# A change to a kernel

A Trainium2 kernel in raw Bass. Each change is traced through the code before it is run; then its result is given, and at the end why.

## The inputs

The reference program's inputs, by name, type and shape:

~~~text
x: float32 [64, 32, 512]
cond_128: float32 [64, 128]
fside_S_0: float32 [32]
L0_cond_W0: float32 [128, 128]
L0_cond_b0: float32 [128]
L0_cond_W1: float32 [128, 128]
L0_cond_b1: float32 [128]
L0_cond_W2: float32 [128, 8]
L0_cond_b2: float32 [8]
L0_cond_weight: float32 [8, 32, 32, 1]
L0_cond_bias_k: float32 [8, 32]
L0_ffn_W_gate: float16 [1792, 512]
L0_ffn_W_up: float16 [1792, 512]
L0_ffn_W_down: float16 [512, 1792]
L1_cond_weight: float32 [32, 8, 9]
L1_cond_c_weight: float32 [32, 128]
L1_ffn_W_base: float32 [512, 512]
L1_ffn_b_base: float32 [512]
L1_ffn_W_router: float32 [8, 512]
L1_ffn_A_stack: float32 [8, 16, 512]
L1_ffn_B_stack: float32 [8, 512, 16]
L2_cond_W0: float32 [128, 128]
L2_cond_b0: float32 [128]
L2_cond_W1: float32 [128, 128]
L2_cond_b1: float32 [128]
L2_cond_W2: float32 [128, 8]
L2_cond_b2: float32 [8]
L2_cond_weight: float32 [8, 32, 32, 1]
L2_cond_bias_k: float32 [8, 32]
L2_ffn_router_weight: float32 [64, 512]
L2_ffn_router_bias: float32 [64]
L2_ffn_expert_bias: float32 [64, 512]
L3_cond_W0: float32 [128, 128]
L3_cond_b0: float32 [128]
L3_cond_W1: float32 [128, 128]
L3_cond_b1: float32 [128]
L3_cond_W2: float32 [128, 8]
L3_cond_b2: float32 [8]
L3_cond_weight: float32 [8, 32, 32, 1]
L3_cond_bias_k: float32 [8, 32]
L3_ffn_weight: float32 [512, 512]
L3_ffn_bias: float32 [512]
L3_ffn_gate_w: float32 [8, 512]
L3_ffn_in_channel_scale: float32 [8, 512]
L3_ffn_out_channel_scale: float32 [8, 512]
~~~

## The kernel

This version passes the check below. Parts that the changes do not touch are left out, as marked.

~~~python
from contextlib import ExitStack
import concourse.bass as bass
from concourse import mybir
F32 = mybir.dt.float32
F32R = mybir.dt.float32r
ALU = mybir.AluOpType
ACT = mybir.ActivationFunctionType
AX = mybir.AxisListType.X
P = 128
D = 512
S = D // P
ROWS = 32
NB = 64
TB = P // ROWS
NT = NB // TB
GT = 4
G = NT // GT
GB = GT * TB
TOK = GT * P
K = 8
# ... lines 21 to 26 left out
E2 = 64
LOWEST = -3.0e38
E3 = 8
NPAD = 96
QUAD = 32
TAPS, PAD = 9, 4
# ... lines 33 to 37 left out
def build(nc, A, out):
    ctx = ExitStack()
    with ctx:
        def sb(name, shape, dt=F32):
            return ctx.enter_context(nc.sbuf_tensor(name, shape, dt))
        def sem(name):
            return ctx.enter_context(nc.semaphore(name))
        def views(t, *widths):
            at, out = 0, []
# ... lines 47 to 50 left out
        x_all = sb("x_all", [P, NT, D])
        xs = sb("xs", [P, GT, D])
        cT = sb("cT", [P, S, TOK])
        with ExitStack() as first:
            cS = [first.enter_context(nc.sbuf_tensor(f"cS{n}", [P, GT, D], F32)) for n in range(2)]
        c_hi = sb("c_hi", [P, S, TOK], F32R)
        c_lo = sb("c_lo", [P, S, TOK], F32R)
        with ExitStack() as first:
            def sb0(name, dt):
                return first.enter_context(nc.sbuf_tensor(name, [P, 2, TOK], dt))
# ... lines 61 to 63 left out
        agg = sb("agg", [P, 3, NT, ROWS])
# ... lines 65 to 83 left out
        wk, kbias, bmask, ident, cwT = views(pack_c, 3 * K * ROWS, 3 * ROWS, TB, P, ROWS)
# ... lines 85 to 94 left out
        stat = sb("stat", [P, 4, GT])
# ... lines 96 to 99 left out
        lg = sb("lg", [P, GT, E2])
# ... lines 101 to 104 left out
        with ExitStack() as first:
            def sb1(name, shape):
                return first.enter_context(nc.sbuf_tensor(name, shape, F32))
            war = sb1("war", [P, S, AR])
            wbase = sb1("wbase", [P, S, D])
            wlb = sb1("wlb", [P, D])
            bbase = sb1("bbase", [P, D])
            hm = sb1("hm", [P, GT, P])
# ... lines 113 to 119 stand in the diff
        lgT = lgT2[:, 0:P]
# ... lines 121 to 127 stand in the diff
        outc3 = sb("outc3", [P, D])
        rcat = sb("rcat", [P, GT, P])
        sgn = sb("sgn", [P, S, D], F32R)
# ... lines 131 to 136 stand in the diff
        bias_dram = nc.dram_tensor("bias_dram", (NB, 4, ROWS), F32).ap()
        ps = ctx.enter_context(nc.psum_tensor("ps", [P, 8, 512], F32))
        def bank(i):
            return ps[:, i, :]
# ... lines 141 to 143 left out
        blk_odd = prod[:].rearrange("p j k o -> p (j k o)")[:, 0:TOK].rearrange("p (j n) -> p j n", j=GT)
        bias_odd = prod[:].rearrange("p j k o -> p (j k o)")[:, TOK:2 * TOK]
        def bias_of(l, g):
            return bias_odd if l == 3 and g % 2 else bias_bc[:]
        def bias_ready(l, g):
            if l < 3:
                return s_bias_bc[l], 16 * (g + 1)
# ... lines 151 to 167 stand in the diff
        s_pack_b = sem("s_pack_b")
        s_pack_c = sem("s_pack_c")
# ... lines 170 to 179 left out
        s_weights23 = sem("s_weights23")
# ... lines 181 to 201 left out
        s_blk = [sem(f"s_blk{i}") for i in range(4)]
        s_cond_mm = [sem(f"s_cond_mm{i}") for i in range(4)]
        s_cT = [sem(f"s_cT{i}") for i in range(4)]
        s_product = [sem(f"s_product{i}") for i in range(4)]
        s_x_new = [sem(f"s_x_new{i}") for i in range(4)]
# ... lines 207 to 220 left out
        s_hmT = sem("s_hmT")
        s_base_bias = sem("s_base_bias")
# ... lines 223 to 228 left out
        s_share = sem("s_share")
        s_expert_rows = sem("s_expert_rows")
        s_wcat_turned = sem("s_wcat_turned")
        s_wT2 = sem("s_wT2")
        s_bias3_even = sem("s_bias3_even")
        s_bias3_odd = sem("s_bias3_odd")
# ... lines 235 to 248 stand in the diff
        s_logits3 = sem("s_logits3")
        s_shifted3 = sem("s_shifted3")
        s_exp3 = sem("s_exp3")
# ... lines 252 to 264 left out
        s_out = sem("s_out")
# ... lines 266 to 272 stand in the diff
        LOWS = (0, 2, 3, 1)
        def chunk_of(t, s):
# ... lines 275 to 296 stand in the diff
        STG = 16 * Q * DT
# ... lines 298 to 300 left out
        def _(sp):
# ... lines 302 to 306 left out
            sp.dma_start(xs[:], xd[:, 0:GT, :]).then_inc(s_staged[0], 16)
            def bias(l, g):
                if l == 3 and g == 0:
                    sp.wait_ge(s_cT[1], G * S)
# ... lines 311 to 313 left out
                elif l == 3:
                    sp.wait_ge(s_cT[3], (g - 1) * S)
                elif l > 0 or g > 0:
                    before, done = (l, g * S) if g else (l - 1, G * S)
                    sp.wait_ge(s_cT[before], done)
                src = bias_dram[g * GB:(g + 1) * GB, l, :].unsqueeze(0).broadcast_to([P, GB, ROWS])
                dst = bias_of(l, g).rearrange("p (b o) -> p b o", o=ROWS)
                sp.dma_start(dst, src).then_inc(bias_ready(l, g)[0], 16)
            def regroup(g):
                for r in range(2):
                    sp.wait_ge(s_y[r], 16 * 2 * (g + 1))
                if g:
                    sp.wait_ge(s_cond_mm[1], g * Q)
                for dt in range(DT):
                    at = 2 - (dt + 1) // 2
                    for q in range(Q):
                        src = y_dram[(dt + 1) % 2, g * GB:(g + 1) * GB, q * P // Q:(q + 1) * P // Q, :]
                        sp.dma_start(stg[dt * ROWS:(dt + 1) * ROWS, q, :, at:at + WIN],
                                     src.rearrange("b p c -> p b c")).then_inc(s_staged[1], 16)
            def put_back(g):
                for j in range(g * GT, (g + 1) * GT):
                    sp.wait_ge(s_parted, j + 1)
# ... lines 336 to 351 stand in the diff
            sp.dma_start(bias_dram, btab[:]).then_inc(s_bias_dram, 16)
            sp.wait_ge(s_bias_dram, 16)
            sp.wait_ge(s_slice[M - 1], 16)
            sp.dma_start(x_all[:], xd).then_inc(s_x, 16)
# ... lines 356 to 364 left out
            for g in range(1, G):
                bias(0, g)
                sp.wait_ge(s_cond_mm[0], g * S)
                sp.dma_start(xs[:], xd[:, g * GT:(g + 1) * GT, :]).then_inc(s_staged[0], 16)
# ... lines 369 to 374 left out
            for n in range(4):
                at, h, to = n * ROWS, n // 2, n % 2
# ... lines 377 to 415 left out
        def _(pool):
# ... lines 417 to 436 left out
            def block_diagonal(l, g):
# ... lines 438 to 444 left out
                dst = blk_of(l, g)
# ... lines 446 to 496 left out
            def base_bias(g):
                for j in range(g * GT, (g + 1) * GT):
                    pool.tensor_tensor(x_all[:, j, :], x_all[:, j, :], bbase[:], ALU.add).then_inc(s_base_bias, 1)
            pool.wait_ge(s_weights1, LOADS1)
            pool.wait_ge(s_parted, NT - GT)
# ... lines 502 to 505 left out
            pool.wait_ge(s_parted, NT)
            base_bias(G - 1)
            pool.wait_ge(s_weights23, LOADS23)
            pool.wait_ge(s_w_hi, 3)
            half = P // 2
            pool.wait_ge(s_base_bias, NT)
            for n, (w, src) in enumerate(((in_w, inc3), (out_w, outc3))):
# ... lines 513 to 515 left out
                pool.wait_ge(s_y[r], 16 * 2 * G)
# ... lines 517 to 528 stand in the diff
                    xg = x_all[:, NT - GT + j, :]
                    pool.tensor_tensor(xg, xg, t1[:, j], ALU.add).then_inc(s_x_new[2], 1)
            def split_x(g):
                hi, lo = halves(g)
                for s in POOL_LOWS:
                    pool.wait_ge(s_scaled_hi, S * g + s + 1)
                    pool.tensor_tensor(lo[:, s], cT3(g)[:, s], hi[:, s].bitcast(F32), ALU.subtract).then_inc(s_scaled_lo_pool, 1)
            def bias_3(g):
                pool.wait_ge(s_cond_mm[3], S * (g + 1))
                pool.dma_start(x_all[:, g * GT:(g + 1) * GT, :], A["bias3"].unsqueeze(1).broadcast_to([P, GT, D]),
                               accum_op=ALU.add).then_inc(s_bias3[g], 16)
            def finish_3(g, js):
                pool.wait_ge(s_bias3[g], 16)
                for j in js:
                    pool.wait_ge(s_rescaled, g * GT + j + 1)
                    xg = x_all[:, g * GT + j, :]
                    pool.tensor_tensor(xg, xg, t1[:, j], ALU.add).then_inc(s_x_new[3], 1)
# ... lines 546 to 561 left out
        def _(pe):
            def mm(o, l, r, start=True, stop=True):
                return pe.matmul(o, l, r, start=start, stop=stop)
            def cols(j):
                return slice(j * P, (j + 1) * P)
# ... lines 567 to 570 left out
            for i in range(3):
                pe.wait_ge(s_gelu, i + 1)
                mm(bank(3 + i)[:, 0:NB], net_w1[:, i * HID:(i + 1) * HID], h1[:, i]).then_inc(s_mlp, 1)
            for i in range(3):
                pe.wait_ge(s_gelu, 3 + i + 1)
                mm(bank(6)[0:NB, i * K:(i + 1) * K], h2[:, i], net_w2[:, i * K:(i + 1) * K]).then_inc(s_mlp, 1)
# ... lines 577 to 580 left out
            mm(bank(3)[:, 0:NT * K], selrep, att_m[:, 0]).then_inc(s_att_spread, 1)
            pe.wait_ge(s_pack_c, 16)
            pe.transpose(bank(0)[:, 0:NB], att_m[:, 0], ident[0:NB, 0:NB]).then_inc(s_att_turned, 1)
            pe.wait_ge(s_att, 9)
            mm(bank(2)[:, 0:NT * K], strip2[:].rearrange("b c o -> b (c o)"), att_m[:, 1])
            mm(bank(2)[:, NT * K:2 * NT * K], selrep, att_m[:, 2]).then_inc(s_att_spread, 1)
            for i in (1, 2):
                ins = pe.transpose(bank(1)[:, (i - 1) * NB:i * NB], att_m[:, i], ident[0:NB, 0:NB])
            ins.then_inc(s_att_turned, 1)
            pe.wait_ge(s_terms, 1)
            mm(bank(0), ones[:], terms).then_inc(s_bias0, 1)
            def nothing():
                pass
            def cond_chunk(l, g, s, b):
                for j in range(GT):
# ... lines 596 to 604 stand in the diff
                for s, b in enumerate(banks):
                    before[s]()
                    cond_chunk(l, g, s, b)
            def gate_up(g, m):
# ... lines 609 to 618 left out
                if m == 0:
                    for s in range(S):
                        pe.wait_ge(s_c_hi, S * g + s + 1)
                        product(0, c_hi, s)
                        if s == 0:
                            pe.wait_ge(s_cT[0], S * g + 2)
# ... lines 625 to 669 left out
            for ready, js in ((s_blk_half, (0, 1)), (s_blk[0], (2, 3))):
                pe.wait_ge(ready, 1)
                for s in range(S):
                    for j in js:
                        ins = mm(bank(4 + s)[:, cols(j)], xs[:, j, cols(s)], blk[:, j])
                    if 3 in js:
                        ins.then_inc(s_cond_mm[0], 1)
# ... lines 677 to 687 left out
            def lora_a_router(g):
                pe.wait_ge(s_weights1, LOADS1)
                pe.wait_ge(s_cT[1], GT * g + GT)
                for j in range(GT):
                    for s in range(S):
                        ins = mm(bank(4 + j)[:, 0:AR], cT[:, s, cols(j)], war[:, s], s == 0, s == S - 1)
                ins.then_inc(s_lora_a, 1)
            def base(g, js, chunks=range(S)):
                for j in js:
                    for s in chunks:
                        mm(bank(j), cT[:, s, cols(j)], wbase[:, s], s == 0, False)
            def turn_hm(g, b):
# ... lines 700 to 708 stand in the diff
                pe.wait_ge(s_hm, g + 1)
# ... lines 710 to 713 left out
                conv(g + 1, Q - 1)
# ... lines 715 to 742 stand in the diff
                        ins = mm(bank(4)[h * E2:(h + 1) * E2, 0:2 * P], wr2[:, s, 0:E2], c[:, h], s == 0, s == S - 1)
                ins.then_inc(s_router2, 1)
            def turn_logits2(g):
                pe.wait_ge(s_lgT2, g + 1)
                for a in range(2):
                    ins = pe.transpose(bank(4)[:, (2 + a) * P:(3 + a) * P], lgT2[:, cols(a)], ident)
                ins.then_inc(s_logits2, 1)
# ... lines 750 to 829 stand in the diff
                    pe.wait_ge(s_osc, GT * g + j + 1)
                passes = [(part, s) for s in chunks for part in (hi, lo)]
                if j == 0:
                    passes = [(hi, s) for s in chunks] + [(lo, s) for s in LOWS]
                for part, s in passes:
                    if j == 0 and part is hi:
                        pe.wait_ge(s_scaled_hi, S * g + s + 1)
                    if j == 0 and part is lo:
                        pe.wait_ge(*low_written(g, s, s_scaled_lo_pool, s_scaled_lo_dve))
                    first, last = s == 0 and part is hi, s == (S - 1 if j else LOWS[-1]) and part is lo
                    ins = mm(bank(j), part[:, s, cols(j)], sgn[:, s], first, last)
                if last:
                    ins.then_inc(s_product[3], 1)
            def turn_routing(g):
                pe.wait_ge(s_rcat, g + 1)
                for j in range(GT):
                    ins = pe.transpose(routing_bank(g)[:, cols(j)], rcat[:, j], ident)
                ins.then_inc(s_rcat_turned, 1)
# ... lines 848 to 858 stand in the diff
                        pe.wait_ge(s_rescaled, GT * (g - 1) + j + 1)
                    mm(bank(j), wT[:, cols(j)], out_w[:]).then_inc(s_out_scale, 1)
            def cond3(g, second):
                free = [(lambda s=s: pe.wait_ge(s_scaled, S * (g - 1) + s + 1)) for s in POOL_LOWS]
                free += [(lambda s=s: pe.wait_ge(s_scaled_lo_dve, 2 * (g - 1) + s + 1)) for s in range(2)]
                cond(3, g, UPPER, [free[0], free[1], lambda: (second(), free[2]()), free[3]])
            lora_a_router(0)
            pe.wait_ge(s_x_new[0], G * GT)
# ... lines 867 to 869 left out
            for g in range(G - 1):
# ... lines 871 to 898 stand in the diff
                    sign_product(g, 1, (1, 2))
                    turn_logits3(g + 1)
# ... lines 901 to 911 stand in the diff
                else:
                    sign_product(g + 1, 0)
                    out_scales(g + 1, (3,))
            for j in range(1, GT - 1):
                sign_product(G - 1, j)
            pe.wait_ge(s_osc, NT)
            for h, n in enumerate(HALVES):
# ... lines 919 to 922 left out
                ins.then_inc(s_product[3], 1)
        @block.scalar
        def _(act):
            def copy(o, i):
                return act.activation(o, i, ACT.Copy)
# ... lines 928 to 931 left out
            for n, dst in enumerate((h1, h2)):
                for i in range(3):
                    at = 3 * n + i
# ... lines 935 to 952 left out
            def layer0(g, more):
                for m in range(M):
# ... lines 955 to 958 left out
                    copy(h_hi[:, m % 2], hff[:, m % 2]).then_inc(s_h_hi, 1)
# ... lines 960 to 963 left out
            copy(btab[:].rearrange("b l o -> b (l o)"), bank(1)[0:NB, 0:4 * ROWS]).then_inc(s_btab, 1)
            copy(biasN, bank(1)[:, P:P + NT]).then_inc(s_biasN, 1)
# ... lines 966 to 968 left out
            def exp(s_ready, s_done, g, width, to=ex):
                act.wait_ge(s_ready, g + 1)
                act.activation(to[:, :, 0:width], lg[:, :, 0:width], ACT.Exp).then_inc(s_done, 1)
            for g in range(G):
                exp(s_shifted1, s_exp1, g, E1)
                act.wait_ge(s_hm_turned, g + 1)
                copy(hmT[:], bank(4 if g < G - 1 else 3)).then_inc(s_hmT, 1)
                if g == 2:
                    act.wait_ge(s_weights23, LOADS23)
                    act.wait_ge(s_product[0], G * GT)
# ... lines 979 to 1037 stand in the diff
                act.wait_ge(s_rcat_turned, g + 1)
                copy(wT[:], routing_bank(g)).then_inc(s_wT3, 1)
                def high(n):
                    act.wait_ge(s_scaled, S * g + n + 1)
                    copy(halves(g)[0][:, n], chunk_of(cT3(g), n)).then_inc(s_scaled_hi, 1)
                def out_scale(j):
                    act.wait_ge(s_out_scale, GT * g + j + 1)
                    copy(osc[:, j], bank(j)).then_inc(s_osc, 1)
# ... lines 1046 to 1052 left out
                for n in range(1, S):
                    high(n)
# ... lines 1055 to 1061 stand in the diff
                return dve.tensor_tensor(o, a, b, op)
            dve.memset(scrap[:], 0.0).then_inc(s_set, 1)
# ... lines 1064 to 1067 left out
            tt(flat, bank(6)[0:NB, 0:3 * K], b2, ALU.add).then_inc(s_att, 1)
# ... lines 1069 to 1071 left out
            tt(att[:], att[:], st0[:, 0].unsqueeze(2).broadcast_to([NB, 3, K]), ALU.subtract).then_inc(s_att, 1)
            dve.wait_ge(s_aexp, 1)
            dve.tensor_reduce(st0[:, 0], att[:], AX, ALU.add).then_inc(s_att, 1)
# ... lines 1075 to 1077 left out
            tt(att[:], att[:], st0[:, 1].unsqueeze(2).broadcast_to([NB, 3, K]), ALU.mult).then_inc(s_att, 1)
# ... lines 1079 to 1088 left out
            for n in range(2):
                js = slice(n * GT // 2, (n + 1) * GT // 2)
# ... lines 1091 to 1105 left out
            def cond1(g):
# ... lines 1107 to 1111 left out
                def add(q):
# ... lines 1113 to 1123 left out
            def residual(l, g, js=range(GT)):
                for j in js:
                    dve.wait_ge(s_product[l], GT * g + j + 1)
                    xt = x_all[:, ds(g * GT + j, 1), :]
                    tt(xt, xt, bank(j).unsqueeze(1), ALU.add).then_inc(s_x_new[l], 1)
# ... lines 1129 to 1171 left out
            def route1(g):
# ... lines 1173 to 1177 left out
                tt(c, head, bc(stat[:, 0], E1), ALU.subtract).then_inc(s_shifted1, 1)
# ... lines 1179 to 1194 left out
                tt(hm[:].rearrange("p j (e r) -> p j e r", r=RANK), h,
                   c.unsqueeze(3).broadcast_to([P, GT, E1, RANK]), ALU.mult).then_inc(s_hm, 1)
            dve.memset(t8[:], -1.0).then_inc(s_set, 1)
            dve.wait_ge(s_set, 3)
            with dve.Fori(0, G - 1) as g:
                route1(g)
# ... lines 1201 to 1216 stand in the diff
                    ins = dve.max(m8[:, j], lt[:, j])
                link(ins, True)
                tt(lg[:], lt, bc(m8[:, :, 0], E2), ALU.subtract).then_inc(s_shifted2, 1)
                before_replace()
# ... lines 1221 to 1229 stand in the diff
                                                   accum_out=tsum[:, j:j + 1])
                ins.then_inc(s_wcat, 1)
# ... lines 1232 to 1244 stand in the diff
                for n, (s, b) in enumerate(chunks, first):
                    dve.wait_ge(s_cond_mm[3], S * g + n + 1)
# ... lines 1247 to 1266 stand in the diff
                link(tt(e, exps3, bc(stat[:, 2], E3), ALU.mult))
                r4 = rcat[:].rearrange("p j (q k) -> p j q k", q=4)
                for q in (0, 2):
                    ins = dve.tensor_copy(r4[:, :, q, 0:E3].bitcast(F32R), e)
                link(ins)
                link(tt(r4[:, :, 1, 0:E3], e, r4[:, :, 0, 0:E3], ALU.subtract))
                assert link.count[0] == PER3
                tt(r4[:, :, 3, 0:E3], e, r4[:, :, 0, 0:E3], ALU.subtract).then_inc(s_rcat, 1)
            def scale_in(g, chunks):
                for s in chunks:
                    dve.wait_ge(s_in_scale, S * g + s + 1)
                    tt(chunk_of(cT3(g), s), cT3(g)[:, s], bank(4 + s), ALU.mult).then_inc(s_scaled, 1)
            def split_x(g, s):
                hi, lo = halves(g)
                dve.wait_ge(s_scaled_hi, S * g + s + 1)
                tt(lo[:, s], chunk_of(cT3(g), s), hi[:, s].bitcast(F32), ALU.subtract).then_inc(s_scaled_lo_dve, 1)
            def scale_out(g, js):
                for j in js:
                    dve.wait_ge(s_product[3], GT * g + j + 1)
                    if g:
                        dve.wait_ge(s_x_new[3], GT * (g - 1) + j + 1)
                    else:
                        dve.wait_ge(s_x_new[2], NT - GT + j + 1)
                    tt(t1[:, j], osc[:, j], bank(j), ALU.mult).then_inc(s_rescaled, 1)
            for g in range(G):
                if g:
# ... lines 1293 to 1298 stand in the diff
                scale_in(g, range(S))
# ... lines 1300 to 1303 left out
                if g == 0:
                    cond3(1, SECOND3[2:], 2)
# ... lines 1306 to 1308 left out
            for h, n in enumerate(HALVES):
                dve.wait_ge(s_product[3], NT + h)
                last = bank(GT - 1 + h)[:, n]
                tt(last, osc[:, GT - 1, n], last, ALU.mult).then_inc(s_rescaled, 1)
                dve.wait_ge(s_bias3[G - 1], 16)
                dve.wait_ge(s_rescaled, NT + h)
                tt(x_all[:, NT - 1, n], x_all[:, NT - 1, n], last, ALU.add).then_inc(s_tail, 1)
def kernel(**inputs):
# ... lines 1317 to 1320 left out
    def cols(a):
        return a.reshape(*a.shape[:-1], P, S).swapaxes(-1, -2).reshape(a.shape)
# ... lines 1323 to 1344 left out
    for r in range(S):
        for tap in range(TAPS):
            at = r + tap - PAD + S
# ... lines 1348 to 1360 left out
    host = {
# ... lines 1362 to 1370 left out
        "eb2": np.tile(cols(v["L2_ffn_expert_bias"]), (2, 1)),
# ... lines 1372 to 1386 left out
~~~

## The check

Each version is built for the chip and then run in the instruction-level simulator with its race detector on. The run must end, and the outputs must be finite and agree with the reference within bounds. A version can fail by a data race, a semaphore race, a deadlock, NaN or inf, wrong values, a read of memory that it has not written, or a refusal by the build. The simulator fills memory that was never written with NaN and refuses most reads of bytes that still belong to an earlier tile. The race detector takes semaphore waits and drains, with what follows from them, as order. Queue order serves between TensorE's matmuls and transposes, except in the row-tile case below; on another engine it does not order a compute instruction's write after an earlier compute instruction's read, whatever the distance. It also counts as data races, when nothing orders them, two engines on one PSUM bank and 32-partition quadrant, reads included; two matmuls from different row tiles of one tiling mode into one bank and quadrant; and two Pool instructions in which different Q7 cores both read or both write the same 16 partitions, the cores being counted from each operand's start partition. A wait on an engine's compute instruction covers its earlier compute instructions. Most reads of SBUF or PSUM bytes last written under another tensor's name are refused, padding included.

## Change 1, to the kernel above

~~~diff
--- before.py
+++ after.py
@@ -113,7 +113,7 @@
             hmT = sb1("hmT", [P, TOK])
         t1 = sb("t1", [P, GT, D])
         osc = sb("osc", [P, GT, D])
-        wT2 = sb("wT2", [P, 2 * P])
+        wT2 = [sb("wT2", [P, 2 * P])]
         wT = sb("wT", [P, TOK], F32R)
         wcat = sb("wcat", [P, GT, E2])
         lgT2 = sb("lgT2", [P, 2 * P])
@@ -121,7 +121,7 @@
         wr2 = sb("wr2", [P, S, NPAD])
         wr3 = sb("wr3", [P, S, NPAD])
         small2 = sb("small2", [P, E2])
-        rbT, tsum, inverse3 = small2[:, 0:1], small2[:, GT:2 * GT], small2[:, 2 * GT:3 * GT]
+        rbT, tsum = small2[:, 0:1], small2[:, GT:2 * GT]
         eb2 = sb("eb2", [P, D])
         wsg = sb("wsg", [P, S, D])
         inc3 = sb("inc3", [P, D])
@@ -131,6 +131,9 @@
         in_w = sb("in_w", [P, D], F32R)
         out_w = sb("out_w", [P, D], F32R)
         cS += [sb(f"cS{n}", [P, GT, D]) for n in (2, 3)]
+        wT2 += [sb("wT2_odd", [P, 2 * P])]
+        share2 = sb("share2", [P, G, GT])
+        inverse2 = sb("inverse2", [P, G, GT])
         y_dram = nc.dram_tensor("y_dram", (2, NB, ROWS * S, WIN), F32).ap()
         w_dram = nc.dram_tensor("w_dram", (ROWS, S, CB * P), F32).ap()
         x_dram = nc.dram_tensor("x_dram", (NB * ROWS, D), F32).ap()
@@ -151,17 +154,21 @@
             return (s_bias3_odd if g % 2 else s_bias3_even), 16 * (g // 2 + 1)
         early_x = stg[:].rearrange("p q b n -> p (q b n)")
         def xT(g):
-            if g < 2:
-                return early_x[:, g * GT * D:(g + 1) * GT * D].rearrange("p (b n) -> p b n", b=TB)
-            return xs[:] if g == 2 else osc[:]
+            if g == 2:
+                return xs[:]
+            n = g % 3
+            return early_x[:, n * GT * D:(n + 1) * GT * D].rearrange("p (b n) -> p b n", b=TB)
         def blk_of(l, g):
             return blk_odd if l == 3 and g % 2 else blk
-        exps3, shares3 = [bank(4)[:, n * P:n * P + GT * E3].rearrange("p (j e) -> p j e", e=E3) for n in (2, 3)]
-        ex_last = bank(5)[:, 0:GT * E2].rearrange("p (j e) -> p j e", e=E2)
+        def router_bank(g):
+            return bank(4 if g else 6)
+        def of_routing3(g, n):
+            return router_bank(g)[:, n * P:n * P + GT * E3].rearrange("p (j e) -> p j e", e=E3)
+        ex_last = bank(7)[:, 0:GT * E2].rearrange("p (j e) -> p j e", e=E2)
         def ex_of(g):
             return ex_last if g == G - 1 else ex[:]
         def cT3(g):
-            return xs if g % 2 else cT
+            return cT if g % 2 else xs
         terms = silu[:, 0]
         prod0 = hff[:].rearrange("p b (j k o) -> p (b j) k o", k=K, o=ROWS)
         s_pack_a = sem("s_pack_a")
@@ -235,14 +242,16 @@
         s_masks2 = sem("s_masks2")
         s_biasN = sem("s_biasN")
         s_x_dram = [sem(f"s_x_dram{g}") for g in range(G)]
+        s_x_dram_last = sem("s_x_dram_last")
         s_xT = [sem(f"s_xT{g}") for g in range(G)]
         s_cS = sem("s_cS")
         s_c_turned = sem("s_c_turned")
         s_lgT2 = sem("s_lgT2")
         s_logits2 = sem("s_logits2")
-        s_cT_last = sem("s_cT_last")
         s_cS_scaled = sem("s_cS_scaled")
-        s_cS_added = [sem(f"s_cS_added{g}") for g in range(G)]
+        s_pool_scaled = sem("s_pool_scaled")
+        s_c_added = sem("s_c_added")
+        s_cS_added = sem("s_cS_added")
         s_rcat_zero = sem("s_rcat_zero")
         s_router3 = sem("s_router3")
         s_lgT3 = sem("s_lgT3")
@@ -266,7 +275,6 @@
         block = ctx.enter_context(nc.Block())
         COND = {0: 0, 2: 1, 3: 2}
         UPPER = [4, 5, 6, 7]
-        ORDER3 = (3, 0, 1, 2)
         MIXED2 = 4 * (G - 1) + 4 * G
         LOADS23 = 16 * 8
         POOL_LOWS, DVE_LOWS = (0, 1), (2, 3)
@@ -275,22 +283,16 @@
             return bank(4 + s) if s in DVE_LOWS else t[:, s]
         def low_written(g, s, by_pool, by_dve):
             return (by_dve, 2 * g + DVE_LOWS.index(s) + 1) if s in DVE_LOWS else (by_pool, 2 * g + s + 1)
-        def order2(g):
-            return tuple((max(g - 1, 0) + n) % GT for n in range(GT))
-        def base2(g):
-            return GT if g == 0 else 0
-        UPDATES2 = (3, 0, 1, 2)
-        def dve_places(g):
-            return GT if g < 2 else GT - 1
-        def stored(g):
-            return sum(dve_places(n) for n in range(g))
+        def rows_bank(g, j):
+            return bank(4 + j if g < 2 else (0, 5, 6, 7)[j])
+        def turned_bank(g, j):
+            return bank(j if g else 4 + j)
         def experts_bank(g, j):
-            return bank((5, 6, 7, 1 if g == G - 1 else g)[j])
-        def weights_bank(g):
-            return bank(7 if g == G - 1 else 4)
+            return bank((0, 5, 7, 1)[j] if g == G - 1 else j)
         def routing_bank(g):
-            return bank(5 if g else 0)
-        SECOND3 = ((3, 3), (0, 2), (1, 3), (2, 2))
+            return bank(5 if g else 6)
+        FIRST3 = (5, 6, 7, 5)
+        SECOND3 = ((3, 2), (0, 3), (1, 2), (2, 3))
         def cT2(g):
             return cS[G - 1] if g == 0 else cT
         HALVES = (slice(0, D // 2), slice(D // 2, D))
@@ -336,16 +338,22 @@
                     dst = y_dram[:, j * TB:(j + 1) * TB].rearrange("h b (c s) n -> (b c) h (s n)", s=S)
                     sp.dma_start(dst, halves_x[:, j % 2].rearrange("p h s c -> p h (s c)")).then_inc(s_y[j % 2], 16)
             def spill(g):
-                sp.wait_ge(s_x_new[1], GT * (g + 1))
-                dst = x_dram[g * TOK:(g + 1) * TOK].rearrange("(j p) n -> p j n", p=P)
-                sp.dma_start(dst, x_all[:, g * GT:(g + 1) * GT, :]).then_inc(s_x_dram[g], 16)
+                parts = ((0, GT, s_x_dram[g]),) if g < G - 1 else ((0, 2, s_x_dram[g]), (2, GT, s_x_dram_last))
+                for j0, j1, done in parts:
+                    sp.wait_ge(s_x_new[1], GT * g + j1)
+                    dst = x_dram[g * TOK + j0 * P:g * TOK + j1 * P].rearrange("(j p) n -> p j n", p=P)
+                    sp.dma_start(dst, x_all[:, g * GT + j0:g * GT + j1, :]).then_inc(done, 16)
             def fetch(g):
                 sp.wait_ge(s_x_dram[g], 16)
                 if g == 0:
                     sp.wait_ge(s_cond_mm[1], G * Q)
                 if g == 2:
                     sp.wait_ge(s_cond_mm[0], G * S)
+                if g == G - 1:
+                    sp.wait_ge(s_cond_mm[2], GT)
                 for j in range(GT):
+                    if g == G - 1 and j == 2:
+                        sp.wait_ge(s_x_dram_last, 16)
                     src = x_dram[(g * GT + j) * P:(g * GT + j + 1) * P].rearrange("(b i) n -> i b n", b=TB)
                     sp.dma_start(xT(g)[j * ROWS:(j + 1) * ROWS], src).then_inc(s_xT[g], 16)
             sp.wait_ge(s_btab, 2)
@@ -517,12 +525,27 @@
             block_diagonal(3, 1)
             pool.wait_ge(s_hmT, G)
             pool.memset(rcat[:], 0.0).then_inc(s_rcat_zero, 1)
+            def add_rows(g):
+                pool.wait_ge(s_x_new[1], G * GT)
+                pool.wait_ge(s_share, g + 1)
+                pool.wait_ge(s_c_turned, GT * (g + 1))
+                for j in (2, 3):
+                    pool.tensor_scalar(cS[g][:, j], cS[g][:, j], share2[:, g, j:j + 1], None,
+                                       ALU.mult).then_inc(s_pool_scaled, 1)
+                for j in (2, 3, 0, 1):
+                    if j < 2:
+                        pool.wait_ge(s_cS_scaled, 2 * g + j + 1)
+                        pool.wait_ge(s_x_new[2], GT * g + j + 1)
+                    else:
+                        pool.wait_ge(s_pool_scaled, 2 * g + j - 1)
+                    xg = x_all[:, g * GT + j, :]
+                    pool.tensor_tensor(xg, xg, cS[g][:, j], ALU.add).then_inc(s_c_added, 1)
             def add_scaled(g):
                 pool.wait_ge(s_x_new[2], GT * (g + 1))
-                pool.wait_ge(s_cS_scaled, GT * (g + 1))
-                pool.dma_start(x_all[:, g * GT:(g + 1) * GT, :], cS[g][:], accum_op=ALU.add).then_inc(s_cS_added[g], 16)
+                pool.wait_ge(s_cS_scaled, 2 * g + GT)
+                pool.dma_start(x_all[:, g * GT:(g + 1) * GT, :], cS[g][:], accum_op=ALU.add).then_inc(s_cS_added, 16)
             for g in range(G - 1):
-                add_scaled(g)
+                add_rows(g)
             def add_experts(js):
                 for j in js:
                     pool.wait_ge(s_expert_rows, j + 1)
@@ -596,9 +619,14 @@
                     x = x_all[:, g * GT + j, cols(s)] if l == 3 else xs[:, j, cols(s)]
                     ins = mm(bank(b)[:, cols(j)], x, blk_of(l, g)[:, j])
                 ins.then_inc(s_cond_mm[l], 1)
+            def x_ready(g):
+                pe.wait_ge(s_x_new[2], GT * (g + 1))
+                pe.wait_ge(s_c_added, GT * (g + 1))
             def cond(l, g, banks, before):
-                if l == 3:
-                    pe.wait_ge(s_cS_added[g], 16)
+                if l == 3 and g == G - 1:
+                    pe.wait_ge(s_cS_added, 16)
+                elif l == 3:
+                    x_ready(g)
                 else:
                     pe.wait_ge(s_staged[l], 16 * (g + 1))
                 pe.wait_ge(s_blk[l], g + 1)
@@ -700,9 +728,9 @@
                 for j in range(GT):
                     ins = pe.transpose(bank(b)[:, cols(j)], hm[:, j], ident)
                 ins.then_inc(s_hm_turned, 1)
-            def lora_b(g):
+            def lora_b(g, js=range(GT)):
                 pe.wait_ge(s_hmT, g + 1)
-                for j in range(GT):
+                for j in js:
                     mm(bank(j), hmT[:, cols(j)], wlb[:], False, True).then_inc(s_product[1], 1)
             def layer1(g):
                 base(g, range(GT))
@@ -715,28 +743,31 @@
                 lora_b(g)
                 lora_a_router(g + 1)
                 pe.wait_ge(s_x_new[1], GT * (g + 1))
-            def mix_rows(g, places):
-                for n in places:
-                    j = order2(g)[n]
+            def mix_rows(g):
+                pe.wait_ge(s_xT[g], 16 * GT)
+                if g == 1:
+                    pe.wait_ge(s_cT[2], GT)
+                if g > 1:
+                    pe.wait_ge(s_cT[2], GT * (g - 1) + 1)
+                for j in range(GT):
                     at = slice(j * ROWS, (j + 1) * ROWS)
+                    for b in range(TB):
+                        ins = mm(rows_bank(g, j)[b * ROWS:(b + 1) * ROWS], agg[at, 1, g * GT + b], xT(g)[at, b])
+                    ins.then_inc(s_cond_mm[2], 1)
+            def turn_c(g, js=range(GT)):
+                for j in js:
+                    pe.wait_ge(s_cS, GT * g + j + 1)
                     if g == 1:
                         pe.wait_ge(s_x_new[1], GT * (G - 1) + j + 1)
-                    if g >= 2 and n == GT - 1:
-                        pe.wait_ge(s_x_new[2], GT * (g - 2) + 1)
-                    for b in range(TB):
-                        ins = mm(bank(base2(g) + j)[b * ROWS:(b + 1) * ROWS], agg[at, 1, g * GT + b], xT(g)[at, b])
-                    ins.then_inc(s_cond_mm[2], 1)
-            def turn_c(g, places=range(GT)):
-                for n in places:
-                    j = order2(g)[n]
-                    pe.wait_ge(s_cS, GT * g + n + 1)
+                    if g > 1 and j < 2:
+                        pe.wait_ge(s_x_new[2], GT * (g - 2) + j + 1)
                     for s in range(S):
-                        ins = pe.transpose(bank(base2(g) + j)[:, cols(s)], cS[g][:, j, cols(s)], ident)
+                        ins = pe.transpose(turned_bank(g, j)[:, cols(s)], cS[g][:, j, cols(s)], ident)
                     ins.then_inc(s_c_turned, 1)
             def router2(g):
-                pe.wait_ge(s_cT[2], stored(g + 1))
-                if g >= 2:
-                    pe.wait_ge(s_cT_last, g - 1)
+                pe.wait_ge(s_cT[2], GT * (g + 1))
+                if g == 0:
+                    pe.wait_ge(s_cS, GT + 1)
                 for s in range(S):
                     c = cT2(g)[:, s].rearrange("p (a h n) -> p h a n", a=2, h=2)
                     for h in range(2):
@@ -750,80 +781,80 @@
             def turn_weights(g):
                 pe.wait_ge(s_wcat, g + 1)
                 for a in range(2):
-                    ins = pe.transpose(weights_bank(g)[:, cols(a)], wcat[:, 2 * a:2 * a + 2].rearrange("p j e -> p (j e)"),
-                                       ident)
+                    ins = pe.transpose(bank(4)[:, cols(a)], wcat[:, 2 * a:2 * a + 2].rearrange("p j e -> p (j e)"), ident)
                 ins.then_inc(s_wcat_turned, 1)
             def experts2(g, a):
                 pe.wait_ge(s_wT2, g + 1)
                 for h in range(2):
                     e = slice(h * E2, (h + 1) * E2)
-                    mm(experts_bank(g, 2 * a + h), wT2[e, cols(a)], eb2[e]).then_inc(s_product[2], 1)
+                    mm(experts_bank(g, 2 * a + h), wT2[g % 2][e, cols(a)], eb2[e]).then_inc(s_product[2], 1)
             def last1(g):
-                base(g, (0, 1))
+                base(g, (0,))
+                base(g, (1,), (0,))
                 pe.wait_ge(s_hm, g + 1)
                 turn_hm(g, 3)
-                pe.wait_ge(s_xT[0], 16 * GT)
                 pe.wait_ge(s_pool_step, MIXED2)
-                mix_rows(0, range(GT))
+                mix_rows(0)
+                base(g, (1,), (1, 2, 3))
+                turn_c(0)
+                lora_b(g, (0, 1))
                 base(g, (2,))
-                turn_c(0)
-                pe.wait_ge(s_hmT, g + 1)
-                base(g, (3,), (0, 1))
-                pe.wait_ge(s_weights23, LOADS23)
-                router2(0)
-                base(g, (3,), (2,))
-                turn_logits2(0)
-                base(g, (3,), (3,))
-                lora_b(g)
-                turn_weights(0)
-                pe.wait_ge(s_xT[1], 16 * GT)
-                mix_rows(1, (0, 1))
-                experts2(0, 0)
-                mix_rows(1, (2, 3))
-                turn_c(1)
+                mix_rows(1)
+                lora_b(g, (2,))
+                base(g, (3,))
+                lora_b(g, (3,))
             def layer2(g):
+                if g == 0:
+                    pe.wait_ge(s_weights23, LOADS23)
+                router2(g)
+                turn_c(g + 1, (0,))
+                turn_logits2(g)
+                turn_c(g + 1, (1, 2, 3))
+                if g + 2 < G:
+                    mix_rows(g + 2)
+                else:
+                    x_ready(0)
+                    pe.wait_ge(s_blk[3], 1)
+                    for s in (0, 1):
+                        cond_chunk(3, 0, s, FIRST3[s])
+                turn_weights(g)
+                pe.wait_ge(s_cT[2], GT * (g + 2))
                 if g:
-                    turn_c(g + 1, (0, 1, 2))
-                    turn_weights(g)
-                    turn_c(g + 1, (3,))
-                    experts2(g, 0)
-                pe.wait_ge(s_cT[2], stored(g + 1) + 1)
-                experts2(g, 1)
-                router2(g + 1)
+                    experts2(g - 1, 1)
                 if g + 2 < G:
-                    pe.wait_ge(s_xT[g + 2], 16 * GT)
-                    mix_rows(g + 2, range(GT))
-                turn_logits2(g + 1)
+                    pe.wait_ge(s_cS, GT * (g + 2) + 1)
+                experts2(g, 0)
             def last2(g):
-                pe.wait_ge(s_cS_added[0], 16)
-                pe.wait_ge(s_blk[3], 1)
-                for s in ORDER3:
-                    if s == ORDER3[-1]:
-                        pe.wait_ge(s_x_new[2], GT * g)
-                    cond_chunk(3, 0, s, s)
-                pe.wait_ge(s_cS_added[1], 16)
-                pe.wait_ge(s_blk[3], 2)
+                router2(g)
+                cond_chunk(3, 0, 2, FIRST3[2])
+                turn_logits2(g)
                 pe.wait_ge(s_cT[3], 1)
-                second_chunk(0)
+                cond_chunk(3, 0, 3, FIRST3[3])
+                pe.wait_ge(s_x_new[2], GT * (g - 1))
+                experts2(g - 1, 1)
                 router3(0)
                 turn_weights(g)
                 turn_logits3(0)
                 pe.wait_ge(s_share, G)
+                pe.wait_ge(s_x_new[2], GT * (g - 1) + 2)
                 experts2(g, 0)
                 experts2(g, 1)
             def second_chunk(n):
                 s, b = SECOND3[n]
+                pe.wait_ge(s_x_new[2], GT * (G - 2) + 3 + n % 2)
+                if n >= 2:
+                    pe.wait_ge(s_cT[3], S + n - 1)
                 cond_chunk(3, 1, s, b)
             def router3(g):
                 pe.wait_ge(s_cT[3], S * (g + 1))
                 for s in range(S):
                     for j in range(GT):
-                        ins = mm(bank(4)[j * QUAD:(j + 1) * QUAD, 0:P], wr3[:, s, 0:QUAD], cT3(g)[:, s, cols(j)],
+                        ins = mm(router_bank(g)[j * QUAD:(j + 1) * QUAD, 0:P], wr3[:, s, 0:QUAD], cT3(g)[:, s, cols(j)],
                                  s == 0, s == S - 1)
                 ins.then_inc(s_router3, 1)
             def turn_logits3(g):
                 pe.wait_ge(s_lgT3, g + 1)
-                pe.transpose(bank(4)[:, P:2 * P], lgT, ident).then_inc(s_logits3, 1)
+                pe.transpose(router_bank(g)[:, P:2 * P], lgT, ident).then_inc(s_logits3, 1)
             def sign_product(g, j, chunks=range(S)):
                 hi, lo = halves(g)
                 if chunks[0] == 0:
@@ -848,11 +879,13 @@
             def in_scales(g):
                 pe.wait_ge(s_wT3, g + 1)
                 for s in range(S):
+                    if g == 0 and s in (1, 3):
+                        pe.wait_ge(s_expert_rows, 2 if s == 1 else 3)
                     mm(bank(4 + s), in_w[:, cols(s)], wT[:]).then_inc(s_in_scale, 1)
             def out_scales(g, js=range(GT)):
                 for j in js:
-                    if g == 0 and j == 1:
-                        pe.wait_ge(s_expert_rows, GT)
+                    if g == 0 and j < 2:
+                        pe.wait_ge(s_expert_rows, 1 if j == 0 else GT)
                     if g == 0 and j > 1:
                         pe.wait_ge(s_cT[3], 2 * S)
                     if g:
@@ -871,28 +904,28 @@
                 layer2(g)
             last2(G - 1)
             turn_routing(0)
+            x_ready(1)
+            pe.wait_ge(s_blk[3], 2)
+            second_chunk(0)
             second_chunk(1)
             pe.wait_ge(s_w_hi, 3)
             pe.wait_ge(s_w_lo, 2)
             pe.wait_ge(s_wT3, 1)
             out_scales(0, (0,))
-            pe.wait_ge(s_expert_rows, GT - 1)
             in_scales(0)
-            pe.wait_ge(s_cT[3], S + 1)
             second_chunk(2)
-            pe.wait_ge(s_cT[3], S + 2)
             second_chunk(3)
             out_scales(0, (1,))
             for g in range(G - 1):
                 sign_product(g, 0)
                 if g == 0:
-                    sign_product(0, 1, (0, 1, 2))
+                    sign_product(0, 1, (0, 1))
+                    router3(1)
                     out_scales(0, (2, 3))
-                    router3(1)
-                    sign_product(0, 1, (3,))
-                    sign_product(0, 2, (0,))
+                    sign_product(0, 1, (2, 3))
                     turn_logits3(1)
-                    sign_product(0, 2, (1, 2, 3))
+                    sign_product(0, 2)
+                    sign_product(0, 3, (0,))
                 else:
                     sign_product(g, 1, (0,))
                     router3(g + 1)
@@ -901,11 +934,11 @@
                     sign_product(g, 1, (3,))
                     sign_product(g, 2)
                 turn_routing(g + 1)
-                sign_product(g, 3, (0, 1))
+                sign_product(g, 3, (1, 2) if g == 0 else (0, 1))
                 in_scales(g + 1)
                 if g + 2 == G:
                     out_scales(g + 1, (0,))
-                sign_product(g, 3, (2, 3))
+                sign_product(g, 3, (3,) if g == 0 else (2, 3))
                 out_scales(g + 1, (0, 1, 2) if g + 2 < G else (1, 2))
                 if g + 2 < G:
                     cond3(g + 2, lambda: out_scales(g + 1, (3,)))
@@ -979,59 +1012,58 @@
                     for dst, src in ((in_w, inc3), (out_w, outc3)):
                         copy(dst[:], src[:]).then_inc(s_w_hi, 1)
                     act.activation(sgn[:], wsg[:], ACT.Sign).then_inc(s_w_hi, 1)
-            def rows_out(g, places):
-                for n in places:
-                    j = order2(g)[n]
-                    act.wait_ge(s_cond_mm[2], GT * g + n + 1)
-                    act.activation(cS[g][:, j], bank(base2(g) + j), ACT.Identity,
+            def rows_out(g, js=range(GT)):
+                for j in js:
+                    act.wait_ge(s_cond_mm[2], GT * g + j + 1)
+                    act.activation(cS[g][:, j], rows_bank(g, j), ACT.Identity,
                                    bias=biasN[:, g * GT + j:g * GT + j + 1]).then_inc(s_cS, 1)
-            def store_last(g):
-                j = order2(g)[GT - 1]
-                act.wait_ge(s_c_turned, GT * (g + 1))
-                copy(cT2(g)[:, :, j * P:(j + 1) * P],
-                     bank(base2(g) + j).rearrange("p (s n) -> p s n", s=S)).then_inc(s_cT_last, 1)
-            def scale_rows(g):
+            def store_c(g, js=range(GT)):
+                for j in js:
+                    act.wait_ge(s_c_turned, GT * g + j + 1)
+                    copy(cT2(g)[:, :, j * P:(j + 1) * P],
+                         turned_bank(g, j).rearrange("p (s n) -> p s n", s=S)).then_inc(s_cT[2], 1)
+            def scale_rows(g, js):
                 act.wait_ge(s_share, g + 1)
                 act.wait_ge(s_c_turned, GT * (g + 1))
-                for j in range(GT):
-                    act.activation(cS[g][:, j], cS[g][:, j], ACT.Copy, scale=stat[:, 3, j:j + 1]).then_inc(s_cS_scaled, 1)
+                for j in js:
+                    act.activation(cS[g][:, j], cS[g][:, j], ACT.Copy, scale=share2[:, g, j:j + 1]).then_inc(s_cS_scaled, 1)
             def logits_out(g):
                 act.wait_ge(s_router2, g + 1)
                 act.activation(lgT2[:], bank(4)[:, 0:2 * P], ACT.Identity, bias=rbT).then_inc(s_lgT2, 1)
             def weights_out(g):
                 act.wait_ge(s_wcat_turned, g + 1)
-                copy(wT2[:], weights_bank(g)[:, 0:2 * P]).then_inc(s_wT2, 1)
+                copy(wT2[g % 2][:], bank(4)[:, 0:2 * P]).then_inc(s_wT2, 1)
             def layer2(g):
                 logits_out(g)
-                if 0 < g < G - 1:
-                    rows_out(g + 1, (0, 1))
+                store_c(g + 1, (0, 1))
                 exp(s_shifted2, s_exp2, g, E2)
-                if 0 < g < G - 1:
-                    rows_out(g + 1, (2, 3))
+                store_c(g + 1, (2, 3))
+                if g + 2 < G:
+                    rows_out(g + 2, (0,))
                 weights_out(g)
-                if g == 0:
-                    rows_out(1, range(GT))
-                elif g + 1 < G:
-                    store_last(g + 1)
-                scale_rows(g)
+                if g + 2 < G:
+                    rows_out(g + 2, (1, 2, 3))
+                scale_rows(g, (0, 1))
             act.wait_ge(s_biasN, 1)
-            rows_out(0, range(GT))
+            rows_out(0)
+            store_c(0)
+            rows_out(1)
             for g in range(G - 1):
                 layer2(g)
             def expert_rows(js):
                 for j in js:
                     act.wait_ge(s_product[2], NT - GT + j + 1)
                     act.activation(t1[:, j], experts_bank(G - 1, j), ACT.Copy,
-                                   scale=inverse3[:, j:j + 1]).then_inc(s_expert_rows, 1)
+                                   scale=inverse2[:, G - 1, j:j + 1]).then_inc(s_expert_rows, 1)
             logits_out(G - 1)
             exp(s_shifted2, s_exp2, G - 1, E2, ex_last)
             for g in range(G):
                 act.wait_ge(s_router3, g + 1)
-                copy(lgT, bank(4)[:, 0:P]).then_inc(s_lgT3, 1)
+                copy(lgT, router_bank(g)[:, 0:P]).then_inc(s_lgT3, 1)
                 if g == 0:
                     weights_out(G - 1)
                 act.wait_ge(s_shifted3, g + 1)
-                act.activation(exps3, lg[:, :, 0:E3], ACT.Exp).then_inc(s_exp3, 1)
+                act.activation(of_routing3(g, 2), lg[:, :, 0:E3], ACT.Exp).then_inc(s_exp3, 1)
                 if g == 0:
                     act.wait_ge(s_share, G)
                     expert_rows((0, 1))
@@ -1055,7 +1087,7 @@
                 for j in range(0 if 0 < g < G - 1 else 1, GT):
                     out_scale(j)
                     if g == 0 and j == 1:
-                        scale_rows(G - 1)
+                        scale_rows(G - 1, range(GT))
         @block.vector
         def _(dve):
             def tt(o, a, b, op):
@@ -1201,16 +1233,12 @@
                 cond1(g + 1)
                 dve.wait_ge(s_base_bias, GT * (g + 1))
                 residual(1, g)
-            def store_c(g):
-                for n, j in enumerate(order2(g)[:dve_places(g)]):
-                    dve.wait_ge(s_c_turned, GT * g + n + 1)
-                    dve.tensor_copy(cT2(g)[:, :, j * P:(j + 1) * P],
-                                    bank(base2(g) + j).rearrange("p (s n) -> p s n", s=S)).then_inc(s_cT[2], 1)
             route1(G - 1)
-            store_c(0)
-            def route2(g, before_replace=lambda: None, before_weights=lambda: None):
+            dve.wait_ge(s_base_bias, NT)
+            residual(1, G - 1)
+            def route2(g, before_replace=lambda: None):
                 link, ex = linker(before2, PER2, g), ex_of(g)
-                inverse = inverse3 if g == G - 1 else stat[:, 2]
+                inverse = inverse2[:, g]
                 lt = bank(4)[:, 2 * P:4 * P].rearrange("p (j e) -> p j e", j=GT)
                 dve.wait_ge(s_logits2, g + 1)
                 for j in range(GT):
@@ -1221,9 +1249,8 @@
                 for j in range(GT):
                     ins = dve.match_replace(rest[:, j], m8[:, j], lt[:, j], LOWEST)
                 link(ins)
-                before_weights()
                 if g:
-                    dve.wait_ge(s_cS_scaled, GT * g)
+                    dve.wait_ge(s_wcat_turned, g)
                 dve.wait_ge(s_exp2, g + 1)
                 for j in range(GT):
                     ins = dve.scalar_tensor_tensor(wcat[:, j], rest[:, j], LOWEST, ex[:, j], ALU.is_equal, ALU.mult,
@@ -1232,13 +1259,15 @@
                 link(dve.tensor_reduce(stat[:, 1], ex, AX, ALU.add))
                 link(dve.reciprocal(inverse, stat[:, 1]))
                 dve.wait_ge(s_wcat, g + 1)
-                tt(stat[:, 3], tsum, inverse, ALU.mult).then_inc(s_share, 1)
+                tt(share2[:, g], tsum, inverse, ALU.mult).then_inc(s_share, 1)
                 assert link.count[0] == PER2
-            def final2(g):
-                for j in UPDATES2:
+            def final2(g, js):
+                for j in js:
                     dve.wait_ge(s_product[2], GT * g + j + 1)
+                    if j >= 2:
+                        dve.wait_ge(s_c_added, GT * g + j - 1)
                     xt = x_all[:, g * GT + j, :]
-                    dve.scalar_tensor_tensor(xt, experts_bank(g, j), stat[:, 2, j:j + 1], xt, ALU.mult,
+                    dve.scalar_tensor_tensor(xt, experts_bank(g, j), inverse2[:, g, j:j + 1], xt, ALU.mult,
                                              ALU.add).then_inc(s_x_new[2], 1)
             def cond3(g, chunks, first=0):
                 dve.wait_ge(*bias_ready(3, g))
@@ -1247,20 +1276,23 @@
                     tt(cT3(g)[:, s], bank(b), bias_of(3, g), ALU.add).then_inc(s_cT[3], 1)
             for g in range(G - 1):
                 route2(g)
-                if g == 0:
-                    dve.wait_ge(s_base_bias, NT)
-                    residual(1, G - 1)
-                store_c(g + 1)
-                final2(g)
-            route2(G - 1, lambda: cond3(0, [(s, s) for s in ORDER3[:1]]), lambda: cond3(0, [(s, s) for s in ORDER3[1:]], 1))
+                if g + 2 == G:
+                    cond3(0, [(s, FIRST3[s]) for s in (0, 1)])
+                if g:
+                    final2(g - 1, (2, 3))
+                final2(g, (0, 1))
+            cond3(0, [(2, FIRST3[2])], 2)
+            route2(G - 1, lambda: cond3(0, [(3, FIRST3[3])], 3))
             dve.wait_ge(s_rcat_zero, 1)
             def route3(g):
                 link = linker(before3, PER3, g)
                 dve.wait_ge(s_logits3, g + 1)
-                lt = bank(4)[:, P:2 * P].rearrange("p (j e) -> p j e", j=GT)[:, :, 0:E3]
-                e = shares3
+                lt = router_bank(g)[:, P:2 * P].rearrange("p (j e) -> p j e", j=GT)[:, :, 0:E3]
+                e, exps3 = of_routing3(g, 3), of_routing3(g, 2)
                 link(dve.tensor_reduce(stat[:, 0], lt, AX, ALU.max))
                 tt(lg[:, :, 0:E3], lt, bc(stat[:, 0], E3), ALU.subtract).then_inc(s_shifted3, 1)
+                if g == 0:
+                    final2(G - 2, (2,))
                 dve.wait_ge(s_exp3, g + 1)
                 link(dve.tensor_reduce(stat[:, 1], exps3, AX, ALU.add))
                 link(dve.reciprocal(stat[:, 2], stat[:, 1]))
@@ -1293,6 +1325,7 @@
                     scale_out(g - 1, range(1))
                 route3(g)
                 if g == 0:
+                    final2(G - 2, (3,))
                     cond3(1, SECOND3[:2])
                 if g:
                     scale_out(g - 1, range(1, GT - 1))
~~~

### Trace

1. The hunks, in order.
 - `wT2` becomes a list of two; `inverse3` goes; `wT2_odd`, `share2` and `inverse2` are added (1024+64+64 bytes per partition, too small to need a sum).
 - `xT(3)` moves from `osc` to the first part of `early_x`. `router_bank` is 6 for g=0 and 4 otherwise. `ex_last` moves to bank 7. `cT3` swaps parity.
 - Semaphores `s_x_dram_last`, `s_pool_scaled` and `s_c_added` are added, `s_cS_added` becomes single, and `s_cT_last` goes.
 - New bank maps: `rows_bank`, `turned_bank`, `experts_bank`, `routing_bank` (6 for g=0), `FIRST3`, `SECOND3`.
 - SP: the last spill is split, and `fetch(3)` waits for `s_cond_mm[2]`.
 - Pool: `add_rows` replaces the accumulating DMA for g<3.
 - PE: `x_ready`, `mix_rows`, `turn_c`, `last1`, `layer2`, `last2`, `second_chunk` and the tail order change.
 - ACT takes over `store_c`, and scales only rows 0 and 1 for g<3.
 - DVE: `final2` is split, and its g=2 rows 2 and 3 move into and behind `route3(0)`.

2. Fetch and spill, with G=4 and GT=4. `spill(3)` waits for `s_x_new[1]` 14 and then 16. `fetch(3)` reads rows j=0,1 after `s_x_dram[3]` and j=2,3 after `s_x_dram_last`. It overwrites the bytes of `xT(0)`; `sp.wait_ge(s_cond_mm[2], GT)` covers all of `mix_rows(0)`. This closes.

3. PSUM in `last1`. `mix_rows(0)` fills banks 4..7, and `rows_out(0)` reads them. `turn_c(0)` rewrites bank 4+j after `s_cS` j+1, and `store_c(0)` reads it. `mix_rows(1)` uses the same banks after `s_cT[2]` 4. Bank 3 holds the turned `hm`; `base(g, (3,))` follows `lora_b(g, (0, 1))`, which waits for `s_hmT` 4. This closes.

4. PSUM in `layer2`.
 - g=0: `router2(0)` needs bank 4, and `s_cS` 5 shows it read. `turn_c(1)` takes banks 0..3 after `s_x_new[1]` 13..16. `mix_rows(2)` takes bank 0 after `s_cT[2]` 5, and banks 5..7 after `s_cS` 8. `experts2(0,0)` takes banks 0,1 after `s_cT[2]` 8 and `s_cS` 9.
 - g=1: `turn_c(2)` on banks 0,1 waits for `s_x_new[2]` 1 and 2. `experts2(0,1)` takes banks 2,3 after `s_cT[2]` 12.
 - g=2: `turn_c(3)` waits for `s_x_new[2]` 5 at j=0, which includes the 4 that frees banks 2,3. First chunks take banks 5,6 after `s_cS` 16.
 Row tiles also agree: bank 4+j, and later 0,5,6,7, keeps one row tile per j. These close.

5. Is `wT2[0]` overwritten too early? `weights_out(2)` waits for `s_wcat_turned` 3. PE issues that turn after `experts2(0,1)`, and TensorE matmuls complete in program order by the Trainium skill's TensorE page. For `wT2[1]`, `turn_weights(3)` follows `experts2(1,1)`. This closes.

6. Is `tsum` rewritten while the share product reads it, now that the `s_cS_scaled` wait is gone? `s_wcat_turned` g does not cover that product. The next write, however, follows `dve.wait_ge(s_exp2, g + 1)`. That comes from `s_shifted2` g+1, a DVE instruction later than the product, so its wait covers it. This closes.

7. Pool operands. `cS[g][:, j]`, `share2` and `x_all` are all SBUF, and `[P,1]` scalars are used. `s_share` g+1 precedes the scalar read, `s_c_turned` frees `cS`, and `s_pool_scaled` 2g+1 and 2g+2 order the scaling before the add. ACT counts reach 6 in `s_cS_scaled`, then 10, which equals `2 * g + GT` at g=3. For rows 2,3 Pool adds first and DVE waits for `s_c_added` 4g+1 and 4g+2; for rows 0,1 DVE goes first. No cycle.

8. Buffers under new parity. `cT3(0)` = `xs` was last read by `mix_rows(2)`, before cond chunk 0 on PE. `cT3(1)` = `cT` was last read by `router2(3)`, before `second_chunk(0)`. `x_ready(1)` on PE also precedes `in_scales(0)`, so Pool is done with `cS[0]` and `cS[1]` before the split halves can be written over them. These close.

9. `last2` banks. Chunk 2 uses bank 7. `ex_last` is written after `s_shifted2` 4, later than DVE's chunk read. `experts2(3,1)` overwrites bank 7 after `s_share` 4. Bank 6 holds chunk 1 until `s_cT[3]` 4 is met; the router then uses it. `turn_routing(0)` takes it after `s_rcat` 1. Bank 5 is reused by `experts2(3,0)` after `s_cT[3]` 4. In `in_scales(0)`, banks 5 and 7 wait for `s_expert_rows` 2 and 3. These close.

10. Who increments `s_x_new[2]`? DVE's `final2` gives 1..12, and Pool's `add_experts` gives four more through `.then_inc(s_x_new[2], 1)`. After the change the DVE order is `final2(2,(0,1))` (10), chunk 2, `route2(3)`, `s_shifted3`, `final2(2,(2,))` (11), the rest of `route3(0)`, then `final2(2,(3,))` (12). Can Pool add before 11 or 12?

11. Following Pool: `add_rows(2)` ends having needed only `s_x_new[2]` 10. `add_experts` then waits for `s_expert_rows` j+1. ACT raises that after `s_router3` 1, `s_shifted3` 1, `s_share` 4 and `s_product[2]` 13. `s_shifted3` is raised before `final2(G - 2, (2,))`, and `s_share` earlier still. On PE, `experts2(3,0)` waits only for `s_x_new[2]` `GT * (g - 1) + 2` = 10. No link of the chain contains update 11 or 12.

12. Thus Pool's first expert add can raise the semaphore from 10 to 11, or from 11 to 12, while DVE is in row 2 or 3. PE's `pe.wait_ge(s_x_new[2], GT * (G - 2) + 3 + n % 2)` in `second_chunk(0)` asks for 11 and in `second_chunk(1)` for 12, meaning that banks 2 and 3 have been read. Either engine's increment can meet the value 12. If Pool's does, the cond matmul may also write bank 2 or 3 beside DVE's read. Before the change all 12 DVE updates came before `route2(3)`, hence before `s_share` 4.

13. Could the call order close it? The calls of `add_experts` are in lines left out. Only a Pool wait placed before them that follows `second_chunk(1)` would. The printed body has no such wait, and `scale_out(0)` needs the expert adds early.

14. Tail counts. `second_chunk(2)` and `(3)` wait for `s_cT[3]` 5 and 6, which are the reads of banks 2,3. `out_scales(0,(2,3))` needs 8. `router3(1)` in bank 4 follows `s_scaled_hi`. `turn_logits3(1)` comes after `out_scales(0,(2,3))`, so ACT can leave its g=0 pass. No deadlock.

15. Slot, bank and count changes hold up elsewhere. The fault found is the shared semaphore `s_x_new[2]`, where Pool's increments 13..16 are no longer ordered after DVE's 11 and 12, while PE waits for exactly those values. The forecast is a semaphore race, the reserve being the unseen place of Pool's calls.

Verdict before the run: it fails with a semaphore race (chance of passing: 36 in 100).

### Result

The version failed with a semaphore race.

~~~text
SemaphoreRace: PE (I-2001) waits for semaphore $169 s_x_new2 >= 12, which can be met by Pool (I-577) (incremented it to 12) and also by Pool (I-577) (incremented it to 12), Pool (I-579) (incremented it to 14): on hardware the wait may pass after either.
~~~

## Trying a fix

Steps 10 to 12 found this fault. PE's wait for `s_x_new2` >= 12 is the one in `second_chunk(1)`. Pool's I-577 made it 12 and I-579 made it 14, so a Pool expert add counted before DVE's `final2(G - 2, (3,))`. Pool must wait for all `NT - GT` DVE updates.

~~~diff
--- before.py
+++ after.py
@@ -548,4 +548,5 @@
                 add_rows(g)
             def add_experts(js):
+                pool.wait_ge(s_x_new[2], NT - GT)
                 for j in js:
                     pool.wait_ge(s_expert_rows, j + 1)
~~~

Pool's four increments now follow DVE's twelfth, so PE's waits for 11 and 12 count only `final2`. No cycle shows: DVE's update 12 needs `s_product[2]` 12, `s_c_added` 10 and `route3(0)`, none of which needs an expert add, and `scale_out(0)` comes later. The counts stay the same. The remaining risk is a second fault in the reordered tail or in left-out lines, which the first message may have hidden; a pass is still the likelier end. Chance of passing: 77 in 100.

The patched version passed the check.

The pass shows that the added wait lets this program run and that no second fault hid behind the first; it settles nothing about a chip. The patch cures the fault but adds more order than needed: no expert add uses row 2 or 3 of g=2. "Pool must wait" is too strong, since a semaphore of its own would do. "the one in `second_chunk(1)`" holds: `second_chunk(3)` and `x_ready(2)` also wait for 12, but behind the wait in `second_chunk(2)` for `s_cT[3]` 5, which follows DVE's twelfth update.

## Why change 1 failed

The rule is the check's: increments that nothing orders must not be able to meet one wait in more than one way. An increment that the wait does not count is safe if it is ordered after the wait or after the counted increments; Pool's first was neither. Earlier, DVE did all four rows of g=2 before it began route 3 of layer 2, hence before `s_share` 4.

A chip could be harmed (not run): PE could write bank 3 before or while DVE reads the expert rows, and the Trainium skill's PSUM page makes simultaneous access a collision with wrong data.

The trace in hindsight. The forecast was right. Steps 10 and 11 decided it, with the part of step 12 on the wait for 12.

Step 12 is false where it says that the cond matmul may write bank 2 beside DVE's read. Before `second_chunk(0)`, PE runs `turn_routing(0)`, which waits for `s_rcat` 1. DVE raises that at the end of `route3(0)`, after `final2(G - 2, (2,))` has read bank 2. Row 3 comes after `route3(0)`, so only bank 3 is exposed.

Step 13 is false in "Only a Pool wait placed before them that follows `second_chunk(1)` would": the wait in the patched version follows only DVE's twelfth update, and it passed.

Step 13 left the call sites of `add_experts` open; the message settles them as far as needed, since Pool did increment to 12. It does not name the PE line that was met.

To carry over. When a change postpones some increments of a semaphore that a second engine also increments, check that the second engine's first increment still follows the last postponed one, for every wait at the values between.
